# A change to a kernel

A Trainium2 kernel in Tile for eight cores. Each change is traced through the code before it is run; then its result is given, and at the end why.

## The inputs

From the reference program:

~~~python
kernel_name = 'mk_flamingo_gated_d1_seqx_r4_231fa4'
~~~

The reference program's inputs, by name, type and shape, before any split over the cores:

~~~text
x: bfloat16 [8, 512, 256]
ctx_1024: bfloat16 [8, 512, 256]
g_xattn: bfloat16 [1]
g_ffn: bfloat16 [1]
L0_xattn_Wq: bfloat16 [256, 256]
L0_xattn_Wkv: bfloat16 [256, 512]
L0_xattn_Wout: bfloat16 [256, 256]
L0_xattn_bout: bfloat16 [256]
L0_ffn_w_red: bfloat16 [256, 16]
L0_ffn_wg: bfloat16 [8, 16]
L0_ffn_w1: bfloat16 [8, 256, 1024]
L0_ffn_b1: bfloat16 [8, 1024]
L0_ffn_w2: bfloat16 [8, 1024, 256]
L0_ffn_b2: bfloat16 [8, 256]
~~~

## The kernel

This version passes the check below. Parts that the changes do not touch are left out, as marked.

~~~python
import concourse.bass as bass
import concourse.tile as tile
from concourse import mybir
import concourse.bass_isa as bisa
from concourse.kernels.custom_comms.mesh import tile_mesh_allgather_device
F32 = mybir.dt.float32
BF = mybir.dt.bfloat16
F16 = mybir.dt.float16
I32 = mybir.dt.int32
ALU = mybir.AluOpType
ACTF = mybir.ActivationFunctionType
AX = mybir.AxisListType
ENG = mybir.EngineType
SAFE = 75.0
def input_shard_spec():
    b = (("core_a", "core_b", "hbm"), None, None)
    return {"x": b, "ctx_1024": b}
def kernel(tc, ins, outs):
    nc = tc.nc
    V, S, G, T = nc.vector, nc.scalar, nc.gpsimd, nc.tensor
    x_d = ins["x"].rearrange("o (j p) d -> p (o j) d", p=128)
    c_d = ins["ctx_1024"].rearrange("o (j p) d -> p (o j) d", p=128)
    from contextlib import ExitStack
    with ExitStack() as st:
        man = st.enter_context(ExitStack())
        man.enter_context(tc.manual_schedule(engines={ENG.PE, ENG.Activation, ENG.DVE, ENG.Pool}))
        cst = st.enter_context(tc.tile_pool(name="cst", bufs=1))
        wk = st.enter_context(tc.tile_pool(name="wk", bufs=1))
        psx = st.enter_context(ExitStack())
        ps = psx.enter_context(tc.tile_pool(name="ps", bufs=2, space=bass.MemoryType.PSUM))
        def big(name, dt=F32, shape=(128, 2, 512)):
            return ps.tile(list(shape), dt, name=name, tag="big", bufs=2)
        def one(name, dt=F32, shape=(128, 512)):
            return ps.tile(list(shape), dt, name=name, tag="one", bufs=3)
        x_sb = cst.tile([128, 4, 256], BF, name="x_sb")
        c_sb = cst.tile([128, 4, 256], BF, name="c_sb")
        wkv = cst.tile([128, 2, 512], BF, name="wkv")
        wq = cst.tile([128, 2, 256], BF, name="wq")
        wo = cst.tile([128, 2, 256], BF, name="wo")
        wred = cst.tile([128, 2, 16], BF, name="wred")
        wg = cst.tile([8, 16], BF, name="wg")
        b1 = cst.tile([128, 1024], BF, name="b1")
        b2 = cst.tile([128, 256], BF, name="b2")
        bo = cst.tile([128, 256], BF, name="bo")
        gx = cst.tile([128, 2], BF, name="gx")
        w1 = cst.tile([128, 8, 2, 1024], BF, name="w1")
        w2 = cst.tile([128, 8, 8, 256], BF, name="w2")
# ... lines 48 to 51 left out
        zz = wk.tile([128, 512], BF, name="zz")
        V.memset(zz[:], 0.0)
        idb = cst.tile([128, 128], BF, name="idb")
        V.memset(idb[:], 1.0)
        G.affine_select(out=idb[:], in_=idb[:], pattern=[[-1, 128]], compare_op=ALU.is_equal, fill=0.0, base=0, channel_multiplier=1)
        mhalf = cst.tile([128, 4], F32, name="mhalf")
        V.memset(mhalf[:], -0.5)
        warm = wk.tile([128, 1], F32, name="warm")
        S.activation(warm[:], mhalf[:, 0:1], ACTF.Exp)
        hme = cst.tile([128, 8, 128], BF, name="hme")
        V.memset(hme[:], 1.0)
        G.affine_select(out=hme[:], in_=hme[:], pattern=[[-16, 8], [0, 128]], compare_op=ALU.is_ge, fill=0.0, base=0, channel_multiplier=1)
        G.affine_select(out=hme[:], in_=hme[:], pattern=[[16, 8], [0, 128]], compare_op=ALU.is_ge, fill=0.0, base=15, channel_multiplier=-1)
        vaug = cst.tile([128, 8, 16, 17], BF, name="vaug")
        V.memset(vaug[:, :, :, 16:17], 1.0)
        cT = cst.tile([128, 2, 512], BF, name="cT")
        xT = cst.tile([128, 2, 512], BF, name="xT")
        xn = cst.tile([128, 4, 256], BF, name="xn")
        kT = cst.tile([128, 2, 1024], BF, name="kT")
        qT = cst.tile([128, 2, 512], BF, name="qT")
        QE = cst.tile([128, 2, 8, 512], BF, name="QE", tag="r16")
        mv4 = wk.tile([128, 4, 2], F32, name="mv4")
        st4 = wk.tile([128, 4, 6], F32, name="st4")
        rs4 = wk.tile([128, 4], F32, name="rs4")
        def ln1_stats(a, b):
            for j in range(a, b):
                V.bn_stats(out=st4[:, j], in_=x_sb[:, j])
            for j in range(a, b):
                V.bn_aggr(out=mv4[:, j], in_=st4[:, j])
            V.tensor_scalar(out=rs4[:, a:b], in0=mv4[:, a:b, 1], scalar1=1e-5, scalar2=None, op0=ALU.add)
            G.tensor_tensor(out=rs4[:, a:b], in0=rs4[:, a:b], in1=mhalf[:, a:b], op=ALU.pow)
        def ln1_norm(a, b):
            for j in range(a, b):
                V.tensor_scalar(out=xn[:, j], in0=x_sb[:, j], scalar1=mv4[:, j, 0:1], scalar2=rs4[:, j:j + 1], op0=ALU.subtract, op1=ALU.mult)
        def ln1_T(a, b):
            n = 128 * (b - a)
            p = one("ptx", BF, (128, 2, n))
            for j in range(a, b):
                for k in range(2):
                    T.transpose(p[:, k, 128 * (j - a):128 * (j - a) + 128], xn[:, j, 128 * k:128 * k + 128], idb[:])
            V.tensor_copy(xT[:, :, 128 * a:128 * b], p[:])
        def proj(dst, w, col, src, eng):
            n = src.shape[-1]
            p = one("pp")
            for k in range(2):
                T.matmul(p[:, 0:n], lhsT=w[:, k, col:col + 128], rhs=src[:, k], start=k == 0, stop=k == 1)
            if eng is S:
                S.copy(dst, p[:, 0:n])
            else:
                V.tensor_copy(dst, p[:, 0:n])
        def vproj(src, base, j0, m):
            p = one("pv")
            for jj in range(m):
                for k in range(2):
                    T.matmul(p[:, 256 * jj:256 * jj + 256], lhsT=src[:, k, 128 * (j0 + jj):128 * (j0 + jj) + 128], rhs=wkv[:, k, 256:512],
                             start=jj == 0 and k == 0, stop=k == 1, skip_group_check=True)
            V.tensor_copy(vaug[:, base:base + m, :, 0:16], p[:, 0:256 * m].rearrange("p (a h d) -> p a h d", a=m, h=16))
        def expand(a, b):
            for hf in range(2):
                for t in range(a, b):
                    V.tensor_tensor(
                        out=QE[:, hf, :, 128 * t:128 * t + 128],
                        in0=qT[:, hf, 128 * t:128 * t + 128].unsqueeze(1).to_broadcast([128, 8, 128]),
                        in1=hme[:],
                        op=ALU.mult,
                    )
        pf = big("pf")
        for i in range(6):
            T.matmul(pf[:, 0], lhsT=zz[:, 0:128], rhs=zz[:], start=True, stop=True)
        pt = big("pt", BF, (128, 2, 512))
        for j in range(4):
            for k in range(2):
                T.transpose(pt[:, k, 128 * j:128 * j + 128], c_sb[:, j, 128 * k:128 * k + 128], idb[:])
        for k in range(2):
            S.copy(cT[:, k], pt[:, k])
# ... lines 127 to 129 left out
        ln1_stats(1, 4)
        proj(kT[:, 0, 0:512], wkv, 0, cT, S)
        for hf in range(2):
            proj(qT[:, hf, 0:128], wq, 128 * hf, xT[:, :, 0:128], V)
        proj(kT[:, 1, 0:512], wkv, 128, cT, S)
        expand(0, 1)
        ln1_norm(1, 4)
        def prologue_rest():
            vproj(cT, 0, 0, 2)
            yield
            ln1_T(1, 4)
            vproj(cT, 2, 2, 2)
            yield
            for hf in range(2):
                proj(kT[:, hf, 512:640], wkv, 256 * 0 + 128 * hf, xT[:, :, 0:128], V)
            vproj(xT, 4, 0, 1)
            yield
            for hf in range(2):
                proj(qT[:, hf, 128:512], wq, 128 * hf, xT[:, :, 128:512], V)
                yield
            expand(1, 2)
            for hf in range(2):
                proj(kT[:, hf, 640:1024], wkv, 128 * hf, xT[:, :, 128:512], V)
                yield
            vproj(xT, 5, 1, 1)
            yield
            vproj(xT, 6, 2, 2)
            yield
            expand(2, 3)
            yield
            expand(3, 4)
        G.memset(b1[:], 0.0)
        G.memset(b2[:], 0.0)
        nc.sync.dma_start(out=wred[:], in_=ins["L0_ffn_w_red"][:, :].rearrange("(k p) f -> p k f", p=128))
        nc.sync.dma_start(out=wg[:], in_=ins["L0_ffn_wg"][:, :])
        nc.sync.dma_start(out=gx[:, 0:1], in_=ins["g_xattn"][:].partition_broadcast(128))
        nc.sync.dma_start(out=gx[:, 1:2], in_=ins["g_ffn"][:].partition_broadcast(128))
        nc.sync.dma_start(out=bo[:], in_=ins["L0_xattn_bout"][:].partition_broadcast(128))
        nc.sync.dma_start(out=wo[:], in_=ins["L0_xattn_Wout"][:, :].rearrange("(k p) f -> p k f", p=128))
        nc.sync.dma_start(out=b1[0:8, :], in_=ins["L0_ffn_b1"][:, :])
        nc.sync.dma_start(out=b2[0:8, :], in_=ins["L0_ffn_b2"][:, :])
        for e in range(8):
            nc.sync.dma_start(out=w1[:, e], in_=ins["L0_ffn_w1"][e].rearrange("(k p) f -> p k f", p=128))
            nc.sync.dma_start(out=w2[:, e], in_=ins["L0_ffn_w2"][e].rearrange("(k p) f -> p k f", p=128))
        idf = cst.tile([128, 128], F32, name="idf")
        idh = cst.tile([128, 128], F16, name="idh")
        G.memset(idf[:], 1.0)
        G.affine_select(out=idf[:], in_=idf[:], pattern=[[-1, 128]], compare_op=ALU.is_equal, fill=0.0, base=0, channel_multiplier=1)
        V.tensor_copy(idh[:], idb[:])
        ones = cst.tile([128, 128], BF, name="ones")
        G.memset(ones[:], 1.0)
        ut = cst.tile([128, 128], BF, name="ut")
        G.affine_select(out=ut[:], in_=ones[:], pattern=[[1, 128]], compare_op=ALU.is_gt, fill=0.0, base=0, channel_multiplier=-1)
        iota = cst.tile([128, 384], F16, name="iota")
        G.iota(iota[:], pattern=[[1, 384]], base=0, channel_multiplier=0, allow_small_or_imprecise_dtypes=True)
        pid4 = cst.tile([128, 4], F32, name="pid4")
        G.iota(pid4[:], pattern=[[128, 4]], base=0, channel_multiplier=1, allow_small_or_imprecise_dtypes=True)
        io8 = cst.tile([128, 8], F32, name="io8")
        G.iota(io8[:], pattern=[[1, 8]], base=0, channel_multiplier=0, allow_small_or_imprecise_dtypes=True)
        ec = cst.tile([128, 8], F32, name="ec")
        G.memset(ec[:], 2.718281828459045)
        attn_slow = cst.tile([128, 4, 256], BF, name="attn_slow")
        G.memset(attn_slow[:], 0.0)
        sqq = wk.tile([128, 2, 512], BF, name="sqq")
        sqk = wk.tile([128, 2, 1024], BF, name="sqk")
        flag_box = []
        def bound():
            for hf in range(2):
                V.tensor_tensor(out=sqk[:, hf], in0=kT[:, hf], in1=kT[:, hf], op=ALU.mult)
                V.tensor_tensor(out=sqq[:, hf], in0=qT[:, hf], in1=qT[:, hf], op=ALU.mult)
                yield
            yield
            pn = one("pn")
            n = 0
            for hf in range(2):
                for src, m in ((sqq, 4), (sqk, 8)):
                    for j in range(m):
                        c = (hf * 4 + j) * 8 if src is sqq else 64 + (hf * 8 + j) * 8
                        T.matmul(pn[:, c:c + 8], lhsT=src[:, hf, 128 * j:128 * j + 128], rhs=hme[:, :, 0], start=n == 0, stop=True, skip_group_check=True)
                        n += 1
            mx2 = wk.tile([128, 2], F32, name="mx2")
            V.reduce_max(out=mx2[:, 0:1], in_=pn[:, 0:64], axis=AX.X)
            V.reduce_max(out=mx2[:, 1:2], in_=pn[:, 64:192], axis=AX.X)
            yield
            pm = one("pm")
            for i in range(2):
                T.transpose(pm[0:1, 128 * i:128 * i + 128], mx2[:, i:i + 1], idf[:])
            mxa = wk.tile([1, 2], F32, name="mxa")
            V.reduce_max(out=mxa[:], in_=pm[0:1, 0:256].rearrange("p (a b) -> p a b", a=2), axis=AX.X)
            fl = wk.tile([1, 1], F32, name="fl")
            V.tensor_tensor(out=fl[:], in0=mxa[:, 0:1], in1=mxa[:, 1:2], op=ALU.mult)
            flb = wk.tile([128, 1], BF, name="flb")
            V.memset(flb[:], 0.0)
            V.tensor_scalar(out=flb[0:1, :], in0=fl[:], scalar1=(SAFE * 4.0) ** 2, scalar2=None, op0=ALU.is_gt)
            yield
            yield
            pf = one("pf")
            T.matmul(pf[:, 0:1], lhsT=ones[:], rhs=flb[:], start=True, stop=True)
            flag = wk.tile([128, 1], I32, name="flag")
            V.tensor_copy(flag[:], pf[:, 0:1])
            yield
            flag_box.append(flag)
        tg = wk.tile([128, 2], F32, name="tg")
        S.activation(tg[:], gx[:], ACTF.Tanh)
        xb = cst.tile([128, 4, 256], F32, name="xb")
        gc = cst.tile([128, 2, 9], F32, name="gc")
        gcs = cst.tile([128, 2, 2, 9], BF, name="gcs")
        wgo = cst.tile([128, 2, 2, 9], BF, name="wgo")
        base9 = cst.tile([128, 4, 9], F32, name="base9")
        def gating_weights():
            for j in range(4):
                V.scalar_tensor_tensor(out=xb[:, j], in0=bo[:], scalar=tg[:, 0:1], in1=x_sb[:, j], op0=ALU.mult, op1=ALU.add)
            pc = one("pc")
            for k in range(2):
                T.matmul(pc[:, 0:16], lhsT=ones[:], rhs=wred[:, k, :], start=k == 0, stop=k == 1)
            yield
            csum = wk.tile([128, 16], F32, name="csum")
            V.tensor_scalar(out=csum[:], in0=pc[:, 0:16], scalar1=1.0 / 256, scalar2=None, op0=ALU.mult)
            wrc = wk.tile([128, 2, 16], F32, name="wrc")
            for k in range(2):
                V.tensor_tensor(out=wrc[:, k], in0=wred[:, k], in1=csum[:], op=ALU.subtract)
            wgf = wk.tile([8, 16], F32, name="wgf")
            wsq = wk.tile([8, 16], F32, name="wsq")
            wss = wk.tile([8, 1], F32, name="wss")
            half8 = wk.tile([8, 1], F32, name="half8")
# ... lines 255 to 270 left out
            wgT = wk.tile([16, 384], F32, name="wgT")
# ... lines 272 to 286 left out
            woT = wk.tile([128, 2, 256], BF, name="woT")
            V.tensor_copy(woT[:], pwo[:])
            yield
            yield
            def times_gc(p, lhs):
                n = 0
                for k in range(2):
                    for w in range(2):
                        T.matmul(p, lhsT=lhs[:, k], rhs=gcs[:, w, k], start=n == 0, stop=n == 3)
                        n += 1
# ... lines 297 to 303 left out
            wgo_f = wk.tile([128, 2, 9], F32, name="wgo_f")
# ... lines 305 to 307 left out
            bb9 = wk.tile([128, 9], F32, name="bb9")
            for j in range(5):
# ... lines 310 to 313 left out
                xf = wk.tile([128, 2, 128], BF, name="xf", tag="xf", bufs=2)
# ... lines 315 to 318 left out
                if j == 0:
                    V.tensor_scalar(out=bb9[:], in0=pl[:, 0:9], scalar1=tg[:, 0:1], scalar2=None, op0=ALU.mult)
                else:
                    V.tensor_tensor(out=base9[:, j - 1], in0=pl[:, 0:9], in1=bb9[:], op=ALU.add)
                yield
        x1 = cst.tile([128, 4, 256], F32, name="x1")
        xn2 = cst.tile([128, 4, 256], BF, name="xn2")
        ol = cst.tile([128, 4, 16], BF, name="ol")
        sc = cst.tile([128, 4], F32, name="sc")
        ohT = cst.tile([128, 512], BF, name="ohT")
        G.memset(ohT[:], 0.0)
        mis = ps.tile([128, 6, 8], F32, name="mis", tag="mis", bufs=1)
        XA = cst.tile([128, 2, 768], BF, name="XA")
        G.memset(XA[:, :, 384:768], 0.0)
        XB = cst.tile([128, 2, 256], BF, name="XB")
        G.memset(XB[:, :, 128:256], 0.0)
        XR = cst.tile([128, 8, 2, 512], BF, name="XR")
        why = "counts and prefix counts of the 512 local tokens, made by this program"
        def load_regs(src, engines, lo, hi):
            _, v = nc.values_load_multi_w_load_instructions(src, engines=engines, min_val=lo, max_val=hi, skip_runtime_bounds_check_because=why)
            return v
        pos = cst.tile([128, 4], F32, name="pos")
        def slots(p_, j, dst):
            junk = wk.tile([128, 8], F32, name="junk", tag="junk", bufs=2)
            V.scalar_tensor_tensor(out=junk[:], in0=p_, scalar=1.0, in1=ol[:, j, 0:8], op0=ALU.mult, op1=ALU.mult, accum_out=dst)
        def post_a(qt, po):
            rc = wk.tile([128, 16, 1], F32, name="rc", tag="rc", bufs=2)
            V.reciprocal(out=rc[:], in_=po[:, :, 16:17])
            at = wk.tile([128, 256], BF, name="at", tag="at", bufs=2)
            V.tensor_tensor(out=at[:].rearrange("p (h d) -> p h d", h=16), in0=po[:, :, 0:16], in1=rc[:].to_broadcast([128, 16, 16]), op=ALU.mult)
            return at
        def post_b(qt, at, box):
# ... lines 351 to 355 left out
            aT = wk.tile([128, 2, 128], BF, name="aT", tag="aT", bufs=2)
# ... lines 357 to 360 left out
            for k in range(2):
                for w in range(2):
                    T.matmul(pl[:, 0:9], lhsT=aT[:, k, :], rhs=wgo[:, w, k], start=n == 0, stop=n == 3)
                    n += 1
            pw2 = one("pw2")
            for k in range(2):
                T.matmul(pw2[:, 0:256], lhsT=aT[:, k, :], rhs=wo[:, k, :], start=k == 0, stop=k == 1)
            lg = wk.tile([128, 9], F32, name="lg", tag="lg", bufs=2)
            V.tensor_tensor(out=lg[:], in0=pl[:, 0:9], in1=base9[:, qt], op=ALU.add)
            m8 = wk.tile([128, 8], F32, name="m8", tag="m8", bufs=2)
            V.max(out=m8[:], in_=lg[:, 0:8])
            V.scalar_tensor_tensor(out=x1[:, qt], in0=pw2[:, 0:256], scalar=tg[:, 0:1], in1=xb[:, qt], op0=ALU.mult, op1=ALU.add)
            ix = wk.tile([128, 8], mybir.dt.uint32, name="ix", tag="ix", bufs=2)
            V.max_index(out=ix[:], in_max=m8[:], in_values=lg[:, 0:8])
            st6 = wk.tile([128, 6], F32, name="st6", tag="st6", bufs=2)
            V.bn_stats(out=st6[:], in_=x1[:, qt])
            ixf = wk.tile([128, 1], F32, name="ixf", tag="ixf", bufs=2)
            V.tensor_copy(ixf[:], ix[:, 0:1])
            mv = wk.tile([128, 2], F32, name="mv", tag="mv", bufs=2)
            V.bn_aggr(out=mv[:], in_=st6[:])
            V.tensor_scalar(out=ol[:, qt, 0:8], in0=io8[:], scalar1=ixf[:], scalar2=None, op0=ALU.is_equal)
            V.tensor_scalar(out=ol[:, qt, 8:16], in0=io8[:], scalar1=ixf[:], scalar2=None, op0=ALU.is_gt)
            rs = wk.tile([128, 1], F32, name="rs", tag="rs", bufs=2)
            V.tensor_scalar(out=rs[:], in0=mv[:, 1:2], scalar1=1e-5, scalar2=None, op0=ALU.add)
# ... lines 385 to 388 left out
            if qt == 3:
# ... lines 390 to 393 left out
                pos3 = wk.tile([128, 1], F32, name="pos3")
                slots(prt[:, 0], 3, pos3[:])
            T.matmul(mis[:, 4:6].rearrange("p a e -> p (a e)"), lhsT=ones[:], rhs=ol[:, qt], start=first, stop=qt == 3, skip_group_check=True)
            if qt == 3:
                cnt = wk.tile([1, 24], I32, name="cnt")
# ... lines 399 to 402 left out
            if qt == 2:
# ... lines 404 to 410 left out
                cA = wk.tile([1, 16], I32, name="cA")
                V.tensor_copy(cA[:], mis[0:1, 4:6].rearrange("p a e -> p (a e)"))
                posA = wk.tile([128, 3], F32, name="posA")
                permA = cst.tile([128, 3, 384], BF, name="permA")
# ... lines 415 to 431 left out
            if qt == 3:
                permB = wk.tile([128, 128], BF, name="permB")
                V.tensor_scalar(out=permB[:], in0=iota[:, 0:128], scalar1=pos3[:], scalar2=None, op0=ALU.is_equal)
                p = one("pgatB", F32, (128, 2, 128))
                for k in range(2):
                    T.matmul(p[:, k], lhsT=xn2[:, 3, 128 * k:128 * k + 128], rhs=permB[:], start=k == 0, stop=True, skip_group_check=True)
                S.copy(XB[:, :, 0:128], p[:])
                box["cnt"] = cnt
                yield
            yield
            ld = wk.tile([128, 8], F32, name="ld", tag="ld", bufs=2)
            V.tensor_scalar(out=ld[:], in0=lg[:, 0:8], scalar1=m8[:, 0:1], scalar2=rs[:], op0=ALU.subtract, op1=ALU.mult)
            es = wk.tile([128, 8], F32, name="es", tag="es", bufs=2)
            G.tensor_tensor(out=es[:], in0=ec[:], in1=ld[:], op=ALU.pow)
            ss = wk.tile([128, 1], F32, name="ss", tag="ss", bufs=2)
            yield
            yield
            V.reduce_sum(out=ss[:], in_=es[:], axis=AX.X)
            V.reciprocal(out=ss[:], in_=ss[:])
            V.tensor_tensor(out=sc[:, qt:qt + 1], in0=ss[:], in1=tg[:, 1:2], op=ALU.mult)
            yield
            for j in range(4):
                T.matmul(mis[:, j], lhsT=ones[:], rhs=ol[:, qt, 8:16], start=False, stop=False, skip_group_check=True)
                if j > qt:
                    T.matmul(mis[:, j], lhsT=ones[:], rhs=ol[:, qt, 0:8], start=False, stop=False, skip_group_check=True)
            T.matmul(mis[:, qt], lhsT=ut[:], rhs=ol[:, qt, 0:8], start=False, stop=True, skip_group_check=True)
            pot = one("pot", BF, (8, 128))
            T.transpose(pot[:], ol[:, qt, 0:8], idb[:])
            V.tensor_copy(ohT[0:8, 128 * qt:128 * qt + 128], pot[:])
        units = []
        for qt in range(4):
            kts = [0, 1, 2, 4, 3] if qt == 0 else [0, 4 + qt, 1, 2, 3] + [4 + i for i in range(qt)]
            for kt in kts:
                for hf in range(2):
                    units.append((qt, kt, hf, kt == kts[0] and hf == 0, kt == kts[-1] and hf == 1))
        prs, pos_ps, ats, box = {}, {}, {}, {}
        tasks = [prologue_rest()]
        LAG = 3
        def step(n):
            for g in tasks[:n]:
                if next(g, tasks) is tasks:
                    tasks.remove(g)
        for u in range(len(units) + LAG):
            if u < len(units):
                qt, kt, hf, first, last = units[u]
                sp = big("sp", F32, (128, 8, 128))
                for q4 in range(2):
                    T.matmul(sp[:, 4 * q4:4 * q4 + 4, :], lhsT=kT[:, hf, 128 * kt:128 * kt + 128],
                             rhs=QE[:, hf, 4 * q4:4 * q4 + 4, 128 * qt:128 * qt + 128], start=True, stop=True)
                pr = prs[u] = wk.tile([128, 8, 128], BF, name="pr", tag="pr", bufs=5)
                S.activation(pr[:], sp[:], ACTF.Exp, scale=0.25)
                if kt == 4 + qt:
                    G.affine_select(out=pr[:], in_=pr[:], pattern=[[0, 8], [1, 128]], compare_op=ALU.is_ge, fill=0.0, base=0, channel_multiplier=-1)
# ... lines 485 to 487 left out
            if v >= 0:
                qt, kt, hf, first, last = units[v]
                if first:
                    pos_ps[qt] = one("po", F32, (128, 16, 17))
                po = pos_ps[qt]
                pr = prs.pop(v)
                for h in range(8):
                    T.matmul(po[:, 8 * hf + h, :], lhsT=pr[:, h, :], rhs=vaug[:, kt, 8 * hf + h, :], start=first and h == 0,
                             stop=last, skip_group_check=True)
                if last:
                    ats[qt] = post_a(qt, po)
                    if qt > 0:
                        tasks.append(post_b(qt, ats[qt], box))
            if u == 5:
                tasks.append(gating_weights())
            if u == 11:
                tasks.append(bound())
            if u == 20:
                while flag_box == []:
                    step(2)
                flreg = nc.values_load(flag_box[0][0:1, 0:1], min_val=0, max_val=1)
                slow_path(tc, flreg, QE, kT, vaug, attn_slow, idb, wk, one)
                tasks.append(post_b(0, ats[0], box))
            step(2)
        while tasks and "cnt" not in box:
            step(1)
        cnt, offB = box["cnt"], box["offB"]
        stB = load_regs(cnt[0:1, 8:16], (ENG.DVE,), 0, 128)
        cn = load_regs(cnt[0:1, 0:8], (ENG.PE, ENG.Activation, ENG.DVE), 1, 512)
        tr = [T.shape_register(e) for e in range(8)]
        tb = [T.shape_register(8 + e) for e in range(8)]
        ar = [S.shape_register(e) for e in range(8)]
        vr = [V.shape_register(e) for e in range(8)]
        for e in range(8):
            V.tensor_copy(XR[:, e, :, bass.ds(offB[e], 128)], XB[:, :, bass.ds(stB[e], 128)])
        for h4 in range(0, 8, 4):
            T.move_shape(tr[h4:h4 + 4], [[(1, cn[e])] for e in range(h4, h4 + 4)])
            T.move_shape(tb[h4:h4 + 4], [[(0, cn[e])] for e in range(h4, h4 + 4)])
            V.move_shape(vr[h4:h4 + 4], [[(1, cn[e])] for e in range(h4, h4 + 4)])
            S.move_shape(ar[h4:h4 + 4], [[(1, cn[e]), (512, 2)] for e in range(h4, h4 + 4)])
        starts = load_regs(cnt[0:1, 16:24], (ENG.DVE,), 0, 512)
        YRs = [cst.tile([128, 2, 512], BF, name=f"YR{i}") for i in range(2)]
        for t in YRs:
            G.memset(t[:], 0.0)
        YT = cst.tile([128, 2, 1024], BF, name="YT")
        hTs, yps = {}, {}
        def up(e, f2):
            if f2 == 0:
                hTs[e] = wk.tile([128, 8, 512], BF, name="hT", tag="hT", bufs=2)
            hp = big("hp")
            for ff in range(2):
                ft = 2 * f2 + ff
                o = hp[:, ff, :].shape_from_register(tr[e])
                T.matmul(o, lhsT=b1[:, 128 * ft:128 * ft + 128], rhs=idb[:, e:e + 1].to_broadcast([128, 512]).shape_from_register(tb[e]), start=True, stop=False)
                for k in range(2):
                    T.matmul(o, lhsT=w1[:, e, k, 128 * ft:128 * ft + 128],
                             rhs=XR[:, e, k].shape_from_register(tr[e]), start=False, stop=k == 1)
            S.activation(hTs[e][:, 2 * f2:2 * f2 + 2, :].shape_from_register(ar[e]), hp[:].shape_from_register(ar[e]), ACTF.Gelu)
        def down(e, f2):
            d = f2 // 2
            if f2 % 2 == 0:
                yps[e, d] = one("yp")
            yp = yps[e, d]
            o = yp[:].shape_from_register(tr[e])
            for ft in range(4 * (f2 % 2), 4 * (f2 % 2) + 4):
                T.matmul(o, lhsT=w2[:, e, ft, 128 * d:128 * d + 128], rhs=hTs[e][:, ft, :].shape_from_register(tr[e]), start=ft == 0, stop=ft == 7)
            if f2 % 2:
                V.tensor_copy(YRs[e % 2][:, d].shape_from_register(vr[e]), yp[:].shape_from_register(vr[e]))
            if f2 == 3:
                V.tensor_copy(YT[:, :, bass.ds(starts[e], 512)], YRs[e % 2][:])
        permT = cst.tile([128, 4, 512], BF, name="permT")
        def way_back():
            posh = wk.tile([128, 4], F16, name="posh")
            for j in range(4):
                slots(mis[:, j], j, pos[:, j:j + 1])
            V.tensor_copy(posh[:], pos[:])
            yield
            pb = one("pb")
            for j in range(4):
                T.matmul(pb[:, 128 * j:128 * j + 128], lhsT=posh[:, j:j + 1].to_broadcast([128, 128]), rhs=idh[:], start=j == 0, stop=True, skip_group_check=True)
            yield
            pbs = wk.tile([128, 512], F16, name="pbs")
            V.tensor_copy(pbs[:], pb[:])
            for s in range(4):
                V.tensor_scalar(out=permT[:, s], in0=pbs[:], scalar1=pid4[:, s:s + 1], scalar2=None, op0=ALU.is_equal)
                yield
            for j in range(4):
# ... lines 575 to 589 left out
        Y = cst.tile([128, 4, 256], BF, name="Y")
        for s in range(4):
# ... lines 592 to 594 left out
            if s % 2:
                S.copy(Y[:, s].rearrange("p (a b) -> p a b", a=2), p[:])
            else:
                V.tensor_copy(Y[:, s].rearrange("p (a b) -> p a b", a=2), p[:])
        ob = cst.tile([128, 4, 256], BF, name="ob")
        for j in range(4):
            p = one("pz")
            for s in range(4):
                T.matmul(p[:, 0:256], lhsT=permT[:, s, 128 * j:128 * j + 128], rhs=Y[:, s], start=s == 0, stop=s == 3)
            V.scalar_tensor_tensor(out=ob[:, j], in0=p[:, 0:256], scalar=sc[:, j:j + 1], in1=x1[:, j], op0=ALU.mult, op1=ALU.add)
        man.close()
        every = cst.tile([128, 8, 1024], BF, name="every", tag="r16")
        tile_mesh_allgather_device(tc, every[:], ob[:].rearrange("p j d -> p (j d)"), "R p f -> S p R f", replica_groups=[list(range(8))])
        nc.sync.dma_start(out=outs[0].rearrange("r (j p) d -> p r j d", p=128), in_=every[:].rearrange("p r (j d) -> p r j d", j=4))
def slow_path(tc, flreg, QE, kT, vaug, attn_slow, idb, wk, one):
    nc = tc.nc
    V, S, G, T = nc.vector, nc.scalar, nc.gpsimd, nc.tensor
    q_flat = QE[:].rearrange("p a h t -> p (a h t)")
    o_flat = attn_slow[:].rearrange("p q d -> p (q d)")
    with tc.If(flreg, preferred_fallthrough_block=False):
        s = wk.tile([128, 2048], F32, name="slow_s", tag="hT", bufs=2)
        w = wk.tile([128, 4096], BF, name="slow_w", tag="hT", bufs=2)
        small = wk.tile([128, 4], F32, name="slow_m")
        mask, p, pT = w[:, 0:896], w[:, 1024:2048], w[:, 2048:3072]
        G.memset(mask, 0.0)
        G.affine_select(out=mask, in_=mask, pattern=[[-1, 896]], compare_op=ALU.is_ge, fill=-1e30, base=384, channel_multiplier=1)
        sp = one("slow_sp")
        pt = one("slow_pt", BF, (128, 1024))
        for hf in range(2):
            with tc.For_i(0, 8) as hh:
                with tc.For_i(0, 4) as qt:
                    for half in range(2):
                        T.matmul(sp[:], lhsT=q_flat[:, bass.ds(hf * 4096 + hh * 512 + qt * 128, 128)],
                                 rhs=kT[:, hf, 512 * half:512 * half + 512], start=True, stop=True)
                        if half == 0:
                            V.tensor_scalar(out=s[:, 0:512], in0=sp[:], scalar1=0.25, scalar2=None, op0=ALU.mult)
                        else:
                            V.scalar_tensor_tensor(out=s[:, 512:1024], in0=sp[:], scalar=0.25, in1=w[:, bass.ds(384 - qt * 128, 512)], op0=ALU.mult, op1=ALU.add)
                    V.reduce_max(out=small[:, 0:1], in_=s[:, 0:1024], axis=AX.X)
                    V.tensor_scalar(out=small[:, 1:2], in0=small[:, 0:1], scalar1=-1.0, scalar2=None, op0=ALU.mult)
                    S.activation(p, s[:, 0:1024], ACTF.Exp, bias=small[:, 1:2], accum_out=small[:, 2:3])
                    V.reciprocal(out=small[:, 3:4], in_=small[:, 2:3])
                    for kt in range(8):
                        T.transpose(pt[:, 128 * kt:128 * kt + 128], w[:, 1024 + 128 * kt:1152 + 128 * kt], idb[:])
                    V.tensor_copy(pT, pt[:])
                    for kt in range(8):
                        T.matmul(sp[:, 0:16], lhsT=w[:, 2048 + 128 * kt:2176 + 128 * kt],
                                 rhs=vaug[:, kt].rearrange("p h d -> p (h d)")[:, bass.ds(hf * 136 + hh * 17, 16)], start=kt == 0, stop=kt == 7)
                    V.tensor_scalar(out=o_flat[:, bass.ds(hf * 128 + hh * 16 + qt * 256, 16)], in0=sp[:, 0:16], scalar1=small[:, 3:4], scalar2=None, op0=ALU.mult)
~~~

## The check

Each version is built for the chip and then run in the instruction-level simulator with its race detector on. The run must end, and the outputs must be finite and agree with the reference within bounds. A version can fail by a data race, a semaphore race, a deadlock, NaN or inf, wrong values, a read of memory that it has not written, or a refusal by the build. The simulator fills memory that was never written with NaN and refuses most reads of bytes that still belong to an earlier tile. Tile gives a tile its slot at its first write; tiles of one tag take their slots in the order in which the code first writes them, while other ready work may be reordered; a deadlock over slots is found when the kernel is built.

## Change 1, to the kernel above

~~~diff
--- before.py
+++ after.py
@@ -1,8 +1,8 @@
 import concourse.bass as bass
 import concourse.tile as tile
 from concourse import mybir
-import concourse.bass_isa as bisa
-from concourse.kernels.custom_comms.mesh import tile_mesh_allgather_device
+from concourse.libnrt import PhysicalAddress
+from concourse.replica_groups import get_dma_mask_from_physical, logical_to_physical_core_id
 F32 = mybir.dt.float32
 BF = mybir.dt.bfloat16
 F16 = mybir.dt.float16
@@ -11,13 +11,37 @@
 ACTF = mybir.ActivationFunctionType
 AX = mybir.AxisListType
 ENG = mybir.EngineType
+GROUP = [list(range(8))]
 SAFE = 75.0
+class Meter:
+    def __init__(self, engine, cost):
+        self.engine, self.cost, self.t = engine, cost, 0.0
+    def __getattr__(self, name):
+        call = getattr(self.engine, name)
+        if name in ("shape_register", "move_shape"):
+            return call
+        def metered(*a, **k):
+            self.t += self.cost(a, k)
+            return call(*a, **k)
+        return metered
+def free_size(ap):
+    if not hasattr(ap, "shape"):
+        return 64
+    n = 1
+    for d in ap.shape[1:]:
+        n *= d
+    return n
+def dve_us(a, k):
+    out = k.get("out", a[0] if a else None)
+    return (100 + 0.7 * max(free_size(x) for x in [out, k.get("in_", out), k.get("in0", out)])) / 960
+def pe_us(a, k):
+    return max(0.025, free_size(k.get("rhs", a[0] if a else None)) / 1950 + 0.003)
 def input_shard_spec():
     b = (("core_a", "core_b", "hbm"), None, None)
     return {"x": b, "ctx_1024": b}
 def kernel(tc, ins, outs):
     nc = tc.nc
-    V, S, G, T = nc.vector, nc.scalar, nc.gpsimd, nc.tensor
+    V, S, G, T = Meter(nc.vector, dve_us), nc.scalar, nc.gpsimd, Meter(nc.tensor, pe_us)
     x_d = ins["x"].rearrange("o (j p) d -> p (o j) d", p=128)
     c_d = ins["ctx_1024"].rearrange("o (j p) d -> p (o j) d", p=128)
     from contextlib import ExitStack
@@ -64,12 +88,14 @@
         G.affine_select(out=hme[:], in_=hme[:], pattern=[[16, 8], [0, 128]], compare_op=ALU.is_ge, fill=0.0, base=15, channel_multiplier=-1)
         vaug = cst.tile([128, 8, 16, 17], BF, name="vaug")
         V.memset(vaug[:, :, :, 16:17], 1.0)
+        every = cst.tile([128, 4, 8, 256], BF, name="every")
+        cc = st.enter_context(tc.collective(replica_groups=GROUP, shared_outs=[every[:]], sems=4))
         cT = cst.tile([128, 2, 512], BF, name="cT")
         xT = cst.tile([128, 2, 512], BF, name="xT")
         xn = cst.tile([128, 4, 256], BF, name="xn")
         kT = cst.tile([128, 2, 1024], BF, name="kT")
         qT = cst.tile([128, 2, 512], BF, name="qT")
-        QE = cst.tile([128, 2, 8, 512], BF, name="QE", tag="r16")
+        QE = {}
         mv4 = wk.tile([128, 4, 2], F32, name="mv4")
         st4 = wk.tile([128, 4, 6], F32, name="st4")
         rs4 = wk.tile([128, 4], F32, name="rs4")
@@ -106,15 +132,16 @@
                     T.matmul(p[:, 256 * jj:256 * jj + 256], lhsT=src[:, k, 128 * (j0 + jj):128 * (j0 + jj) + 128], rhs=wkv[:, k, 256:512],
                              start=jj == 0 and k == 0, stop=k == 1, skip_group_check=True)
             V.tensor_copy(vaug[:, base:base + m, :, 0:16], p[:, 0:256 * m].rearrange("p (a h d) -> p a h d", a=m, h=16))
-        def expand(a, b):
+        def expand(t):
+            QE[t] = cst.tile([128, 2, 8, 128], BF, name="QE", tag="QE", bufs=2)
             for hf in range(2):
-                for t in range(a, b):
-                    V.tensor_tensor(
-                        out=QE[:, hf, :, 128 * t:128 * t + 128],
-                        in0=qT[:, hf, 128 * t:128 * t + 128].unsqueeze(1).to_broadcast([128, 8, 128]),
-                        in1=hme[:],
-                        op=ALU.mult,
-                    )
+                V.tensor_tensor(
+                    out=QE[t][:, hf],
+                    in0=qT[:, hf, 128 * t:128 * t + 128].unsqueeze(1).to_broadcast([128, 8, 128]),
+                    in1=hme[:],
+                    op=ALU.mult,
+                )
+                yield
         pf = big("pf")
         for i in range(6):
             T.matmul(pf[:, 0], lhsT=zz[:, 0:128], rhs=zz[:], start=True, stop=True)
@@ -132,8 +159,10 @@
         for hf in range(2):
             proj(qT[:, hf, 0:128], wq, 128 * hf, xT[:, :, 0:128], V)
         proj(kT[:, 1, 0:512], wkv, 128, cT, S)
-        expand(0, 1)
+        for _ in expand(0):
+            pass
         ln1_norm(1, 4)
+        self0 = []
         def prologue_rest():
             vproj(cT, 0, 0, 2)
             yield
@@ -143,21 +172,18 @@
             for hf in range(2):
                 proj(kT[:, hf, 512:640], wkv, 256 * 0 + 128 * hf, xT[:, :, 0:128], V)
             vproj(xT, 4, 0, 1)
+            self0.append(1)
             yield
             for hf in range(2):
                 proj(qT[:, hf, 128:512], wq, 128 * hf, xT[:, :, 128:512], V)
                 yield
-            expand(1, 2)
+            yield from expand(1)
             for hf in range(2):
                 proj(kT[:, hf, 640:1024], wkv, 128 * hf, xT[:, :, 128:512], V)
                 yield
             vproj(xT, 5, 1, 1)
             yield
             vproj(xT, 6, 2, 2)
-            yield
-            expand(2, 3)
-            yield
-            expand(3, 4)
         G.memset(b1[:], 0.0)
         G.memset(b2[:], 0.0)
         nc.sync.dma_start(out=wred[:], in_=ins["L0_ffn_w_red"][:, :].rearrange("(k p) f -> p k f", p=128))
@@ -190,10 +216,11 @@
         G.memset(ec[:], 2.718281828459045)
         attn_slow = cst.tile([128, 4, 256], BF, name="attn_slow")
         G.memset(attn_slow[:], 0.0)
-        sqq = wk.tile([128, 2, 512], BF, name="sqq")
-        sqk = wk.tile([128, 2, 1024], BF, name="sqk")
         flag_box = []
         def bound():
+            sq = wk.tile([128, 4096], BF, name="sq", tag="hT", bufs=2)
+            sqq = sq[:, 0:1024].rearrange("p (h t) -> p h t", h=2)
+            sqk = sq[:, 1024:3072].rearrange("p (h t) -> p h t", h=2)
             for hf in range(2):
                 V.tensor_tensor(out=sqk[:, hf], in0=kT[:, hf], in1=kT[:, hf], op=ALU.mult)
                 V.tensor_tensor(out=sqq[:, hf], in0=qT[:, hf], in1=qT[:, hf], op=ALU.mult)
@@ -231,14 +258,14 @@
             flag_box.append(flag)
         tg = wk.tile([128, 2], F32, name="tg")
         S.activation(tg[:], gx[:], ACTF.Tanh)
-        xb = cst.tile([128, 4, 256], F32, name="xb")
+        x1 = cst.tile([128, 4, 256], F32, name="x1")
         gc = cst.tile([128, 2, 9], F32, name="gc")
         gcs = cst.tile([128, 2, 2, 9], BF, name="gcs")
         wgo = cst.tile([128, 2, 2, 9], BF, name="wgo")
         base9 = cst.tile([128, 4, 9], F32, name="base9")
         def gating_weights():
             for j in range(4):
-                V.scalar_tensor_tensor(out=xb[:, j], in0=bo[:], scalar=tg[:, 0:1], in1=x_sb[:, j], op0=ALU.mult, op1=ALU.add)
+                V.scalar_tensor_tensor(out=x1[:, j], in0=bo[:], scalar=tg[:, 0:1], in1=x_sb[:, j], op0=ALU.mult, op1=ALU.add)
             pc = one("pc")
             for k in range(2):
                 T.matmul(pc[:, 0:16], lhsT=ones[:], rhs=wred[:, k, :], start=k == 0, stop=k == 1)
@@ -321,7 +348,6 @@
                 else:
                     V.tensor_tensor(out=base9[:, j - 1], in0=pl[:, 0:9], in1=bb9[:], op=ALU.add)
                 yield
-        x1 = cst.tile([128, 4, 256], F32, name="x1")
         xn2 = cst.tile([128, 4, 256], BF, name="xn2")
         ol = cst.tile([128, 4, 16], BF, name="ol")
         sc = cst.tile([128, 4], F32, name="sc")
@@ -332,6 +358,9 @@
         G.memset(XA[:, :, 384:768], 0.0)
         XB = cst.tile([128, 2, 256], BF, name="XB")
         G.memset(XB[:, :, 128:256], 0.0)
+        YRs = [cst.tile([128, 2, 512], BF, name=f"YR{i}") for i in range(2)]
+        for t in YRs:
+            G.memset(t[:], 0.0)
         XR = cst.tile([128, 8, 2, 512], BF, name="XR")
         why = "counts and prefix counts of the 512 local tokens, made by this program"
         def load_regs(src, engines, lo, hi):
@@ -369,7 +398,7 @@
             V.tensor_tensor(out=lg[:], in0=pl[:, 0:9], in1=base9[:, qt], op=ALU.add)
             m8 = wk.tile([128, 8], F32, name="m8", tag="m8", bufs=2)
             V.max(out=m8[:], in_=lg[:, 0:8])
-            V.scalar_tensor_tensor(out=x1[:, qt], in0=pw2[:, 0:256], scalar=tg[:, 0:1], in1=xb[:, qt], op0=ALU.mult, op1=ALU.add)
+            V.scalar_tensor_tensor(out=x1[:, qt], in0=pw2[:, 0:256], scalar=tg[:, 0:1], in1=x1[:, qt], op0=ALU.mult, op1=ALU.add)
             ix = wk.tile([128, 8], mybir.dt.uint32, name="ix", tag="ix", bufs=2)
             V.max_index(out=ix[:], in_max=m8[:], in_values=lg[:, 0:8])
             st6 = wk.tile([128, 6], F32, name="st6", tag="st6", bufs=2)
@@ -444,8 +473,8 @@
             es = wk.tile([128, 8], F32, name="es", tag="es", bufs=2)
             G.tensor_tensor(out=es[:], in0=ec[:], in1=ld[:], op=ALU.pow)
             ss = wk.tile([128, 1], F32, name="ss", tag="ss", bufs=2)
-            yield
-            yield
+            for _ in range(6 if qt == 3 else 2):
+                yield
             V.reduce_sum(out=ss[:], in_=es[:], axis=AX.X)
             V.reciprocal(out=ss[:], in_=ss[:])
             V.tensor_tensor(out=sc[:, qt:qt + 1], in0=ss[:], in1=tg[:, 1:2], op=ALU.mult)
@@ -464,20 +493,39 @@
             for kt in kts:
                 for hf in range(2):
                     units.append((qt, kt, hf, kt == kts[0] and hf == 0, kt == kts[-1] and hf == 1))
-        prs, pos_ps, ats, box = {}, {}, {}, {}
-        tasks = [prologue_rest()]
+        prs, pos_ps, ats, box, exps = {}, {}, {}, {}, {}
+        pro = prologue_rest()
+        tasks = [pro]
         LAG = 3
         def step(n):
             for g in tasks[:n]:
                 if next(g, tasks) is tasks:
                     tasks.remove(g)
+        def finish_task(g):
+            while g in tasks:
+                if next(g, tasks) is tasks:
+                    tasks.remove(g)
+        late = {"V": 0.0, "T": 0.0}
+        def paced():
+            late["V"] = max(0.0, late["V"] - 0.9)
+            late["T"] = max(0.0, late["T"] - 0.18)
+            for g in list(tasks):
+                if late["V"] > 0.4 or late["T"] > 0.25:
+                    break
+                v0, t0 = V.t, T.t
+                if next(g, tasks) is tasks:
+                    tasks.remove(g)
+                late["V"] += V.t - v0
+                late["T"] += T.t - t0
         for u in range(len(units) + LAG):
             if u < len(units):
                 qt, kt, hf, first, last = units[u]
+                if first and qt >= 2:
+                    finish_task(exps[qt])
                 sp = big("sp", F32, (128, 8, 128))
                 for q4 in range(2):
                     T.matmul(sp[:, 4 * q4:4 * q4 + 4, :], lhsT=kT[:, hf, 128 * kt:128 * kt + 128],
-                             rhs=QE[:, hf, 4 * q4:4 * q4 + 4, 128 * qt:128 * qt + 128], start=True, stop=True)
+                             rhs=QE[qt][:, hf, 4 * q4:4 * q4 + 4], start=True, stop=True)
                 pr = prs[u] = wk.tile([128, 8, 128], BF, name="pr", tag="pr", bufs=5)
                 S.activation(pr[:], sp[:], ACTF.Exp, scale=0.25)
                 if kt == 4 + qt:
@@ -496,19 +544,33 @@
                              stop=last, skip_group_check=True)
                 if last:
                     ats[qt] = post_a(qt, po)
-                    if qt > 0:
+                    if qt > 1:
+                        while qt == 3 and tasks:
+                            step(1)
                         tasks.append(post_b(qt, ats[qt], box))
-            if u == 5:
-                tasks.append(gating_weights())
-            if u == 11:
-                tasks.append(bound())
-            if u == 20:
-                while flag_box == []:
-                    step(2)
+            if u == 4:
+                gat = gating_weights()
+                tasks.append(gat)
+            if u == 10:
+                exps[2] = expand(2)
+                tasks.append(exps[2])
+                bnd = bound()
+                tasks.append(bnd)
+            if u == 25:
+                finish_task(gat)
+                finish_task(bnd)
                 flreg = nc.values_load(flag_box[0][0:1, 0:1], min_val=0, max_val=1)
-                slow_path(tc, flreg, QE, kT, vaug, attn_slow, idb, wk, one)
+                slow_path(tc, flreg, qT, hme, kT, vaug, attn_slow, idb, wk, one)
+                exps[3] = expand(3)
+                tasks.append(exps[3])
                 tasks.append(post_b(0, ats[0], box))
-            step(2)
+                tasks.append(post_b(1, ats[1], box))
+            paced()
+            if u == 7:
+                while self0 == []:
+                    step(1)
+            if u == 9:
+                finish_task(pro)
         while tasks and "cnt" not in box:
             step(1)
         cnt, offB = box["cnt"], box["offB"]
@@ -526,9 +588,6 @@
             V.move_shape(vr[h4:h4 + 4], [[(1, cn[e])] for e in range(h4, h4 + 4)])
             S.move_shape(ar[h4:h4 + 4], [[(1, cn[e]), (512, 2)] for e in range(h4, h4 + 4)])
         starts = load_regs(cnt[0:1, 16:24], (ENG.DVE,), 0, 512)
-        YRs = [cst.tile([128, 2, 512], BF, name=f"YR{i}") for i in range(2)]
-        for t in YRs:
-            G.memset(t[:], 0.0)
         YT = cst.tile([128, 2, 1024], BF, name="YT")
         hTs, yps = {}, {}
         def up(e, f2):
@@ -562,6 +621,8 @@
                 slots(mis[:, j], j, pos[:, j:j + 1])
             V.tensor_copy(posh[:], pos[:])
             yield
+            yield
+            yield
             pb = one("pb")
             for j in range(4):
                 T.matmul(pb[:, 128 * j:128 * j + 128], lhsT=posh[:, j:j + 1].to_broadcast([128, 128]), rhs=idh[:], start=j == 0, stop=True, skip_group_check=True)
@@ -603,13 +664,26 @@
                 T.matmul(p[:, 0:256], lhsT=permT[:, s, 128 * j:128 * j + 128], rhs=Y[:, s], start=s == 0, stop=s == 3)
             V.scalar_tensor_tensor(out=ob[:, j], in0=p[:, 0:256], scalar=sc[:, j:j + 1], in1=x1[:, j], op0=ALU.mult, op1=ALU.add)
         man.close()
-        every = cst.tile([128, 8, 1024], BF, name="every", tag="r16")
-        tile_mesh_allgather_device(tc, every[:], ob[:].rearrange("p j d -> p (j d)"), "R p f -> S p R f", replica_groups=[list(range(8))])
-        nc.sync.dma_start(out=outs[0].rearrange("r (j p) d -> p r j d", p=128), in_=every[:].rearrange("p r (j d) -> p r j d", j=4))
-def slow_path(tc, flreg, QE, kT, vaug, attn_slow, idb, wk, one):
+        out_v = outs[0].rearrange("r (j p) d -> p j r d", p=128)
+        for arm in tc.SwitchCoreId([ENG.Pool, ENG.SP], n=256):
+            rank = arm.logical % 8
+            chip = arm.logical - rank
+            phys = [logical_to_physical_core_id(chip + i, arm.node_id_4) for i in range(8)]
+            masks = [get_dma_mask_from_physical(phys[i], phys[0]) for i in range(8)]
+            if rank:
+                dst = PhysicalAddress.from_phys(phys[0], node_id=arm.node_id_4)
+                for j in range(4):
+                    cc.remote_dma(every[:, j, rank], ob[:, j], remote_sem=cc.sems[j], pid=dst.pnc, routing_id=dst.rid, dma_engine_mask=masks[rank])
+            else:
+                cc.wait_entry_barrier(synchronizes=[every[:]])
+                for j in range(4):
+                    nc.sync.dma_start(out=out_v[:, j, 0], in_=ob[:, j])
+                for j in range(4):
+                    cc.wait_inc(cc.sems[j], sum(m.bit_count() for m in masks[1:]), acquire=[every[:]])
+                    nc.sync.dma_start(out=out_v[:, j, 1:8], in_=every[:, j, 1:8])
+def slow_path(tc, flreg, qT, hme, kT, vaug, attn_slow, idb, wk, one):
     nc = tc.nc
     V, S, G, T = nc.vector, nc.scalar, nc.gpsimd, nc.tensor
-    q_flat = QE[:].rearrange("p a h t -> p (a h t)")
     o_flat = attn_slow[:].rearrange("p q d -> p (q d)")
     with tc.If(flreg, preferred_fallthrough_block=False):
         s = wk.tile([128, 2048], F32, name="slow_s", tag="hT", bufs=2)
@@ -623,8 +697,10 @@
         for hf in range(2):
             with tc.For_i(0, 8) as hh:
                 with tc.For_i(0, 4) as qt:
+                    V.tensor_tensor(out=w[:, 3072:3200], in0=qT[:, hf, bass.ds(qt * 128, 128)],
+                                    in1=hme[:].rearrange("p h t -> p (h t)")[:, bass.ds(hh * 128, 128)], op=ALU.mult)
                     for half in range(2):
-                        T.matmul(sp[:], lhsT=q_flat[:, bass.ds(hf * 4096 + hh * 512 + qt * 128, 128)],
+                        T.matmul(sp[:], lhsT=w[:, 3072:3200],
                                  rhs=kT[:, hf, 512 * half:512 * half + 512], start=True, stop=True)
                         if half == 0:
                             V.tensor_scalar(out=s[:, 0:512], in0=sp[:], scalar1=0.25, scalar2=None, op0=ALU.mult)
~~~

### Trace

1. The diff in order.
- Imports and `GROUP`. `Meter` wraps nc.vector and nc.tensor and adds a cost estimate to `t`.
- `every` becomes its own tile `[128, 4, 8, 256]`, with a `tc.collective` of 4 semaphores.
- `QE` becomes a dict of per-`t` tiles, tag "QE", `bufs=2`; `expand(t)` becomes a generator.
- `self0` marks the end of the third prologue step; `expand(1)` is yielded from the prologue, and expands 2 and 3 leave it.
- `sqq`/`sqk` become views of `sq`, tag "hT". `xb` is merged into `x1`. `YRs` and their memsets move earlier.
- `post_b` gets 6 yields instead of 2 at qt 3; `way_back` gets two more yields.
- `step(2)` per unit becomes `paced()`, with forced finishes at u = 7, 9 and 25 and before the first unit of qt ≥ 2.
- The all-gather becomes remote DMAs to rank 0, with per-`j` waits. `slow_path` builds its masked q in `w[:, 3072:3200]`.

2. Meter. `shape_register` and `move_shape` pass through. `S` stays bare, so `if eng is S` still holds. `V.memset(zz[:], 0.0)` takes `a[0]` as out; `T.transpose` has no `rhs`, so its cost uses `a[0]`. The calls themselves are unchanged. What `.shape` gives for a register-shaped operand is not shown.

3. Space per partition. QE: 16384 to 2·4096 = 8192 bytes. `every` used to share r16 and now takes 16384 alone. Removed: `sqq` 2048, `sqk` 4096, `xb` 4096. Net: +8192 − 10240 = −2048 bytes. No growth.

4. QE slots. Units: qt 0 has 5·2 = 10 (u 0–9), qt 1 has 12 (u 10–21), qt 2 has 14 (u 22–35), qt 3 has 16 (u 36–51). QE[2] is queued at u = 10, after the last read of QE[0] at u = 9 has been issued. QE[3] is queued at u = 25, after the last read of QE[1] at u = 21. `finish_task(exps[qt])` precedes first use. Two slots suffice.

5. hT tag. `sq` is 4096 bf16 = 8192 bytes, as are `slow_s`, `slow_w` and `hT`. `finish_task(bnd)` at u = 25 comes before `slow_path`, so `sq` is fully read before `slow_w` needs a slot. Closed.

6. x1 in place. `gating_weights` writes `x1[:, j]`; `post_b` reads it as `in1` with the same `out`, element on element, both starting at partition 0. `finish_task(gat)` precedes every `post_b`. Legal and ordered.

7. slow_path. hme flat at `hh * 128` is head hh's mask, and QE was the same product qT·hme. Columns 3072:3200 lie clear of `mask` (0:896), `p` (1024:2048) and `pT` (2048:3072). PSUM tag "one" (3 bufs): at u = 25, v = 22 has opened `po` for qt 2, plus `slow_sp` and `slow_pt` = 3; gat and bnd have finished. Fits.

8. Pacing of the prologue. Question: does everything a unit reads get written by an instruction emitted earlier? Old: `step(2)` at every u, so the third prologue step ran at u = 2. That step holds `proj(kT[:, hf, 512:640], ...)`. New: `paced()` breaks while `late["T"] > 0.25`, and T decays by only 0.18 per unit.
- Step 1, `vproj(cT, 0, 0, 2)`: 4 matmuls, rhs 256 wide, each 256/1950 + 0.003 = 0.134; T += 0.537. V copy of 512: (100 + 358)/960 = 0.477.
- u = 0: runs step 1. T = 0.537, V = 0.477.
- u = 1: T = 0.357 > 0.25, break.
- u = 2: T = 0.177, V = 0, so step 2 runs: `ln1_T(1, 4)` makes 6 transposes of 128 columns, 6·0.0686 = 0.412, plus vproj 0.537 = 0.949. T = 1.126. V: 0.664 + 0.477 = 1.141.
- u = 3: T = 0.946, break. u = 4: 0.766 (gat is appended, but the break comes before any task). u = 5: 0.586. u = 6: 0.406, break.
- u = 7: T = 0.226, V = 0; step 3 runs here, at the end of the trip.

9. Who reads kT 512:640 first? `kts = [0, 1, 2, 4, 3] if qt == 0` is not in the diff. Units: u 0,1 kt 0; u 2,3 kt 1; u 4,5 kt 2; u 6,7 kt 4; u 8,9 kt 3. At u = 6 the loop emits `T.matmul(sp..., lhsT=kT[:, hf, 128 * kt:128 * kt + 128]` with kt = 4, hf = 0, that is `kT[:, 0, 512:640]`; at u = 7 it emits hf = 1. Both come before `paced()` of the same trip. The forced `if u == 7: while self0 == []` also stands after the unit's matmuls. It would cover kt 4 at u = 8, an order the list does not have.

10. Does another line write those bytes first? `proj(kT[:, 0, 0:512], ...)` and `proj(kT[:, 1, 0:512], ...)` cover only columns 0:512. No memset of kT is printed. The left-out lines 127–129 sit before the first kT projections; nothing printed suggests that they write kT. Dependencies follow the order in which code is written, so the later `proj` becomes a write after this read and cannot supply it. PE is manually scheduled, so the matmul is not moved behind it. The two score matmuls at u = 6 therefore load never-written weights, on every schedule.

11. Consequence further on. NaN weights would make `sp` and `pr` NaN for kt 4; the affine_select fills only the masked half. The read itself comes first.

12. vaug for the same tile: kt 4 is read at v = 6, u = 9, after step 3 at u = 7. In time. kT 640:1024 and QE[1] are first read from u = 10, after `finish_task(pro)` at u = 9. In time.

13. post_b order. 0 precedes 1 in `tasks`; 2 joins at u = 38; 3 joins after a full drain. `at` (bufs 2): at[2] at u = 38 needs post_b(0) to have read at[0]; pacing gives 13 trips for that. Where `way_back` starts against the longer post_b(3) lies in left-out lines, so it is not decided here.

14. Exchange. Each sender writes `every[:, j, rank]`, disjoint by rank; rank 0 waits per `j` on the sum of mask bits, then stores 1:8, while 0 comes from `ob`. Only rank 0 writes `outs`. The Trainium skill does not say what the collective's entry barrier gives senders; no fault is printed.

15. Weighing: the exchange and the slots show nothing certain. The read of `kT[:, 0, 512:640]` at u = 6 before its first write at u = 7 follows from printed constants and is met early. The forecast is a read of unwritten memory, with NaN as the alternative way it may surface.

Verdict before the run: it reads memory that it has not written, or goes out of bounds (chance of passing: 8 in 100).

### Result

The version read memory that it had not written, or went out of bounds.

~~~text
concourse.bass_interp.WorkerFailure: Worker process crashed during simulation: 1 (exit code 1), 2 (exit code 1), 3 (exit code 1), 4 (exit code 1), 5 (exit code 1), 6 (exit code 1), 7 (exit code 1), 8 (exit code 1)
Worker 1 raised RuntimeError: Attempt to read data for sbuf tensor kT_144 (id: 29) accessed memory that's uninitialized
(The other workers' errors are in this exception's `raised`, and on stderr.)
~~~

## Trying a fix

Steps 8 to 10 found this fault: the uninitialized read of kT_144 fits the score matmul at u = 6, while the forced step under if u == 7 comes afterwards. A repair can emit that prologue step before unit 6, by the end of trip u = 5.

~~~diff
--- before.py
+++ after.py
@@ -567,5 +567,5 @@
                 tasks.append(post_b(1, ats[1], box))
             paced()
-            if u == 7:
+            if u == 5:
                 while self0 == []:
                     step(1)
~~~

At the end of u = 5 the loop calls step(1) on pro, the first task, until self0 is filled, so kT columns 512:640 are written before unit 6 reads them. The rest of pro still ends at u = 9, before unit 10. No tile is added; the three PSUM tiles involved are used up within the step. The entry barrier, the exchange and the left-out parts of way_back were hidden by the early stop and remain the main risk. Chance of passing: 80 in 100.

The patched version passed the check.

The pass confirms that emitting the third prologue step by the end of trip 5 removes the uninitialized read, and that nothing behind it fails the check; the patched version was not run on a chip. It cures the fault. It gives up the pacing of that one step, whose cost `late` no longer counts. A forced loop placed ahead of unit 6's matmuls would also do.

## Why change 1 failed

The bytes of a tile that a matmul reads must be written by an instruction emitted before it, unless another core sends them; the rule comes from the message and the code. Before the change, `step(2)` on every trip protected these lines: it ran the third prologue step on trip 2, well ahead of unit 6. A chip would be harmed too, because on the code's order the matmul takes stale SBUF bytes as keys (not run).

The trace in hindsight. The forecast was right, by the right cause. Steps 8 to 10 decided it: T stands at 0.537 after trip 0, reaches 1.126 on trip 2 and falls to 0.226 on trip 7, too late for the first reader. These recount.

Step 8 holds in "V: 0.664 + 0.477 = 1.141": `ln1_T` copies 2·384 = 768 elements, (100 + 538)/960 = 0.664, and V, 0.477 after trip 0, has fallen to 0 by trip 1.

Step 10 left open lines 127 to 129, and the message settles them: they did not write all the bytes read. Step 13 left open where `way_back` starts, and step 14 what the entry barrier gives the senders; both pass the check in the patched version, as do the slots of steps 4, 5 and 7.

To carry over. When a fixed step per trip is replaced by cost-based pacing, run the pacing by hand and compare the trip of each producer, and of any forced finish, with the trip of the first reader in the unit order.
